# A change to a kernel

A Trainium2 kernel in Tile for eight cores. Each change is traced through the code before it is run; then its result is given, and at the end why.

## The inputs

From the reference program:

~~~python
kernel_name = 'mk_perceiver_d1_seqx_r4_2c4d3d'
~~~

The reference program's inputs, by name, type and shape, before any split over the cores:

~~~text
x: bfloat16 [32, 64, 256]
ctx_1024: bfloat16 [32, 1601, 256]
fside_1x16xSxS2_0: bfloat16 [1, 16, 64, 1601]
L0_xattn_wq: bfloat16 [256, 16, 16]
L0_xattn_bq: bfloat16 [16, 16]
L0_xattn_wk: bfloat16 [256, 16, 16]
L0_xattn_bk: bfloat16 [16, 16]
L0_xattn_wv: bfloat16 [256, 16, 16]
L0_xattn_bv: bfloat16 [16, 16]
L0_xattn_wo: bfloat16 [16, 16, 256]
L0_xattn_bo: bfloat16 [256]
L0_attn_Wq: bfloat16 [256, 2048]
L0_attn_Wk: bfloat16 [256, 256]
L0_attn_Wv: bfloat16 [256, 256]
L0_attn_Wg: bfloat16 [256, 96]
L0_attn_Wo: bfloat16 [2048, 256]
L0_ffn_W_router: bfloat16 [256, 8]
L0_ffn_b_router: bfloat16 [8]
L0_ffn_W1: bfloat16 [8, 256, 1024]
L0_ffn_b1: bfloat16 [8, 1024]
L0_ffn_W2: bfloat16 [8, 1024, 256]
L0_ffn_b2: bfloat16 [8, 256]
~~~

## The kernel

This version passes the check below. Lines that stand in the diff are not repeated here, as marked.

~~~python
# ... lines 1 to 3 stand in the diff
BF = mybir.dt.bfloat16
F32 = mybir.dt.float32
ACT = mybir.ActivationFunctionType
ALU = mybir.AluOpType
AX = mybir.AxisListType
NB = 4
S = 64
D = 256
LK = 1601
# ... lines 13 to 18 stand in the diff
def _constants():
    ident = np.eye(128, dtype=np.float32)
    r = np.arange(128)
    qmask = np.stack([((r % 64) // 16 == hh) * 0.25 for hh in range(4)], 1)
    em = np.stack([((r // 16) % 2 == e) * 1.0 for e in range(2)], 1)
    tail = (r >= 128 - (LK - 1536)).astype(np.float32)[:, None]
    key, b = r % 64, r // 64
    q = np.arange(64)
    cm = np.zeros((128, 2, 64), np.float32)
    for bb in range(2):
        cm[:, bb, :] = (b[:, None] == bb) & (q[None, :] >= key[:, None])
    mean = np.stack([(b == bb) / 64.0 for bb in range(2)], 1)
    sel = np.zeros((128, 2, 2, 128), np.float32)
    for bb in range(2):
        for rr in range(2):
            sel[63 + 64 * bb, bb, rr, 64 * rr : 64 * rr + 64] = 1.0
    cols = np.concatenate([qmask, em, tail], 1).astype(np.float32)
    big = np.concatenate(
        [ident, cm.reshape(128, -1), mean, sel.reshape(128, -1)], 1
    ).astype(ml_dtypes.bfloat16)
    return cols, big
def kernel(tc, ins, outs):
    nc = tc.nc
    PE, ACTE, DVE, POOL, SP = nc.tensor, nc.scalar, nc.vector, nc.gpsimd, nc.sync
    out = outs[0]
    x_d = ins["x"].rearrange("b s d -> (b s) d")
    ctx_d = ins["ctx_1024"]
    bias_d = ins["fside_1x16xSxS2_0"].rearrange("o h q k -> (o h q) k")
# ... lines 47 to 71 stand in the diff
            return t
# ... lines 73 to 150 stand in the diff
            for t in range(2):
                PE.transpose(tp[:, t, :], xn[:, 128 * t : 128 * t + 128], ident)
            r = wp.tile([128, 2, 128], BF, name=name, tag="xnT")
# ... lines 154 to 160 stand in the diff
            xnT = to_T(xn, "xn1T")
            for c in range(2):
                qp = ppt([128, 128])
                for t in range(2):
                    PE.matmul(qp[:], lhsT=wq[:, t, c], rhs=xnT[:, t, :], start=t == 0, stop=t == 1)
                for hh in range(4):
                    DVE.tensor_scalar(
                        Qb[:, c, 2 * h : 2 * h + 2, hh, :],
# ... lines 169 to 184 stand in the diff
                    kp = ppt([128, 512])
                    for t in range(2):
                        PE.matmul(
                            kp[:, :n], lhsT=wk[:, t, c], rhs=cT[:, t, n0 : n0 + n],
# ... lines 189 to 194 stand in the diff
                    for j in range(m):
                        for t in range(2):
                            PE.matmul(
# ... lines 198 to 238 stand in the diff
            DVE.tensor_tensor(tt[:], av[:, 0], rs[:], ALU.mult)
            for a in range(2):
# ... lines 241 to 264 stand in the diff
                    for r in range(2):
                        PE.matmul(kp[64 * r : 64 * r + 64, v, :], lhsT=aWk[:, t, 64 * v : 64 * v + 64],
# ... lines 267 to 272 stand in the diff
            for t in range(2):
                PE.matmul(vp[:, 256:352], lhsT=xT[:, t, :], rhs=aWg[:, t, :], start=t == 0, stop=t == 1)
            Vx = wp.tile([128, 4, 65], BF, name="aVx", tag="aVx")
            DVE.memset(Vx[:, :, 64:65], 1.0)
            DVE.tensor_copy(Vx[:, :, 0:64], vp[:, 0:256].rearrange("p (v d) -> p v d", v=4))
            ez = wp.tile([128, 96], F32, name="ez", tag="ez")
            ACTE.activation(ez[:], vp[:, 256:352], ACT.Exp, scale=-1.0)
            DVE.tensor_scalar(ez[:], ez[:], 1.0, None, ALU.add)
            gt = wp.tile([128, 96], F32, name="gt", tag="gt")
            DVE.reciprocal(gt[:], ez[:])
            g3 = gt[:].rearrange("p (h j) -> p h j", j=3)
            gs = wp.tile([128, 32], F32, name="gs", tag="gs")
# ... lines 285 to 335 stand in the diff
                for r in range(2):
                    PE.matmul(vmp[64 * r : 64 * r + 64, v, :], lhsT=Vx[:, v, 0:64], rhs=meanc,
                              start=True, stop=True)
            gcp = cp_[:, 16:48].rearrange("p (b m) -> p b m", b=2)
            for b in range(2):
                for r in range(2):
                    PE.matmul(gcp[:, b], lhsT=selc[:, b, r, :], rhs=gc[:, :, r],
                              start=r == 0, stop=r == 1)
            vm = wp.tile([128, 4, 2], F32, name="vm", tag="vm")
            DVE.tensor_copy(vm[:], vmp)
            cv = wp.tile([128, 16, 2], F32, name="cv", tag="cv")
            for b in range(2):
# ... lines 348 to 379 stand in the diff
            top = wp.tile([128, 8], F32, name="top", tag="top")
            DVE.max(top[:], lgt[:])
            dl = wp.tile([128, 8], F32, name="dl", tag="dl")
            DVE.tensor_scalar(dl[:], lgt[:], top[:, 0:1], None, ALU.subtract)
            ex = wp.tile([128, 8], F32, name="ex", tag="ex")
            ACTE.activation(ex[:], dl[:], ACT.Exp)
            wm = wp.tile([128, 8], F32, name="wm", tag="wm")
            ws = wp.tile([128, 1], F32, name="ws", tag="ws")
            DVE.scalar_tensor_tensor(wm[:], lgt[:], top[:, 1:2], ex[:], ALU.is_ge, ALU.mult,
                                     accum_out=ws[:])
            wr = wp.tile([128, 1], F32, name="wr", tag="wr")
            DVE.reciprocal(wr[:], ws[:])
# ... lines 392 to 437 stand in the diff
            inc = cc.remote_dma_broadcast_einops(
                every[:], fin[:].rearrange("p h d -> p (h d)"), remote_sem=recv, repeat="R p f -> S p R f")
            cc.wait_inc(recv, inc, acquire=[every[:]])
        out_v = out.rearrange("b s d -> (b s) d").rearrange("(r h p) d -> p r h d", r=8, h=2)
        for h in range(2):
            SP.dma_start(out=out_v[:, :, h, :], in_=every[:].rearrange("p r (h d) -> p r h d", h=2)[:, :, h, :])
~~~

## The check

Each version is built for the chip and then run in the instruction-level simulator with its race detector on. The run must end, and the outputs must be finite and agree with the reference within bounds. A version can fail by a data race, a semaphore race, a deadlock, NaN or inf, wrong values, a read of memory that it has not written, or a refusal by the build. The simulator fills memory that was never written with NaN and refuses most reads of bytes that still belong to an earlier tile. Tile gives a tile its slot at its first write; tiles of one tag take their slots in the order in which the code first writes them, while other ready work may be reordered; a deadlock over slots is found when the kernel is built. The race detector takes semaphore waits and drains, with what follows from them, as order. Queue order serves between TensorE's matmuls and transposes, except in the row-tile case below; on another engine it does not order a compute instruction's write after an earlier compute instruction's read, whatever the distance. It also counts as data races, when nothing orders them, two engines on one PSUM bank and 32-partition quadrant, reads included; two matmuls from different row tiles of one tiling mode into one bank and quadrant; and two Pool instructions in which different Q7 cores both read or both write the same 16 partitions, the cores being counted from each operand's start partition. A wait on an engine's compute instruction covers its earlier compute instructions. Most reads of SBUF or PSUM bytes last written under another tensor's name are refused, padding included.

## Change 1, to the kernel above

~~~diff
--- before.py
+++ after.py
@@ -1,3 +1,4 @@
+import contextlib
 import numpy as np
 import ml_dtypes
 from concourse import bass, mybir
@@ -13,6 +14,8 @@
 NKT = 13
 KEYS0 = [k * 128 for k in range(12)] + [LK - 128]
 EPS = 1e-5
+NRING = 5
+FILL = [2900] * 15 + [3700] * 13
 def input_shard_spec():
     every = ("core_a", "core_b", "hbm")
     return {"x": (every, None, None), "ctx_1024": (every, None, None)}
@@ -47,25 +50,17 @@
     cols_np, big_np = _constants()
     cols_d = nc.inline_tensor(cols_np, name="kc_cols")
     big_d = nc.inline_tensor(big_np, name="kc_big")
-    import contextlib
     with contextlib.ExitStack() as st:
         cp = st.enter_context(tc.sbuf_pool(name="consts", bufs=1))
         wp = st.enter_context(tc.sbuf_pool(name="work", bufs=2))
         lgp = st.enter_context(tc.psum_pool(name="lgp", bufs=2))
         avp = st.enter_context(tc.psum_pool(name="avp", bufs=1))
         pp = st.enter_context(tc.psum_pool(name="pp", bufs=3))
+        st.enter_context(tc.manual_schedule(engines={mybir.EngineType.PE}))
         def ppt(shape, dt=F32):
             return pp.tile(shape, dt, name="pp_t", tag="pp")
-        x_sb = cp.tile([128, 2, D], BF, name="x_sb")
-        SP.dma_start(out=x_sb[:], in_=x_d.rearrange("(h p) d -> p h d", p=128))
-        big = cp.tile([128, big_np.shape[1]], BF, name="big")
-        SP.dma_start(out=big[:], in_=big_d[:, :])
-        cols = cp.tile([128, cols_np.shape[1]], F32, name="cols")
-        SP.dma_start(out=cols[:], in_=cols_d[:, :])
-        ident = big[:, 0:128]
-        cmask = big[:, 128:256].rearrange("p (b q) -> p b q", b=2)
-        meanc = big[:, 256:258]
-        selc = big[:, 258:770].rearrange("p (b r m) -> p b r m", b=2, r=2)
+        def wide(shape, dt=F32):
+            return lgp.tile(shape, dt, name="lg", tag="lg")
         def wload(name, ap, shape, eng=SP):
             t = cp.tile(shape, BF, name=name)
             eng.dma_start(out=t[:], in_=ap)
@@ -73,78 +68,94 @@
         def w2d(n):
             a = ins[n]
             return a.rearrange("d h k -> d (h k)") if len(a.shape) == 3 else a
-        def qk_load(name):
-            t = cp.tile([128, 2, 2, 128], BF, name=name)
-            v = w2d("L0_xattn_" + name).rearrange("(t p) (g c r) -> t c p g r", p=128, g=2, c=2)
-            for i in range(2):
-                for c in range(2):
-                    SP.dma_start(out=t[:, i, c, :].rearrange("p (g r) -> p g r", g=2), in_=v[i, c])
-            return t
-        wk = qk_load("wk")
+        def tpm(n):
+            return w2d(n).rearrange("(t p) m -> p t m", p=128)
         ctxT = {}
         def load_ctx(b):
             t = wp.tile([128, 2, NKT * 128], BF, name="ctxT", tag="ctxT")
             SP.dma_start_transpose(out=t[:, :, 0:1536], in_=ctx_d[b, 0:1536, :])
             SP.dma_start_transpose(out=t[:, :, 1536:1664], in_=ctx_d[b, LK - 128 : LK, :])
             ctxT[b] = t
+        big = cp.tile([128, big_np.shape[1]], BF, name="big")
+        x_sb = cp.tile([128, 2, D], BF, name="x_sb")
+        cols = cp.tile([128, cols_np.shape[1]], F32, name="cols")
+        eb = cp.tile([128, NKT, 1024], BF, name="eb", tag="eb")
+        wk0 = wload("wk0", tpm("L0_xattn_wk"), [128, 2, 256], ACTE)
+        ACTE.dma_start(out=x_sb[:], in_=x_d.rearrange("(h p) d -> p h d", p=128))
         load_ctx(0)
-        wq = qk_load("wq")
-        wv = wload("wv", w2d("L0_xattn_wv").rearrange("(t p) m -> p t m", p=128), [128, 2, 256])
+        ACTE.dma_start(out=big[:], in_=big_d[:, :])
+        wq0 = wload("wq0", tpm("L0_xattn_wq"), [128, 2, 256], ACTE)
+        ACTE.dma_start(out=cols[:], in_=cols_d[:, :])
+        ident = big[:, 0:128]
+        cmask = big[:, 128:256].rearrange("p (b q) -> p b q", b=2)
+        meanc = big[:, 256:258]
+        selc = big[:, 258:770].rearrange("p (b r m) -> p b r m", b=2, r=2)
         stage = cp.tile([70, 128], BF, name="stage")
-        SP.dma_start(out=stage[0:64, :], in_=ins["L0_ffn_b1"].rearrange("e (c p) -> (e c) p", p=128))
+        POOL.dma_start(out=stage[0:64, :], in_=ins["L0_ffn_b1"].rearrange("e (c p) -> (e c) p", p=128))
         for i, n in enumerate(("L0_xattn_bk", "L0_xattn_bq")):
             v = ins[n].rearrange("(g c h) k -> c g (h k)", g=2, c=2)
-            SP.dma_start(
+            POOL.dma_start(
                 out=stage[64 + 2 * i : 66 + 2 * i, :].rearrange("c (g r) -> c g r", g=2), in_=v
             )
-        SP.dma_start(out=stage[68:70, :], in_=ins["L0_xattn_bv"].rearrange("(a h) k -> a (h k)", a=2))
-        eb = cp.tile([128, NKT, 1024], BF, name="eb", tag="eb")
-        for k0 in (0, 384, 768, 1152):
-            SP.dma_start_transpose(
-                out=eb[:, k0 // 128 : k0 // 128 + 3, :], in_=bias_d[:, k0 : k0 + 384]
-            )
-            if k0 == 0:
-                load_ctx(1)
-        SP.dma_start_transpose(out=eb[:, 12:13, :], in_=bias_d[:, LK - 128 : LK])
+        POOL.dma_start(out=stage[68:70, :], in_=ins["L0_xattn_bv"].rearrange("(a h) k -> a (h k)", a=2))
+        wv = wload("wv", tpm("L0_xattn_wv"), [128, 2, 256], POOL)
+        def load_bias(k, n):
+            k0 = KEYS0[k]
+            SP.dma_start_transpose(out=eb[:, k : k + n, :], in_=bias_d[:, k0 : k0 + 128 * n])
+        load_bias(0, 2)
+        load_bias(2, 4)
+        load_ctx(1)
+        load_bias(6, 6)
+        load_bias(12, 1)
         wo = wload("wo", ins["L0_xattn_wo"].rearrange("(a h) k f -> (h k) a f", a=2), [128, 2, 256])
         bo = wload("bo", ins["L0_xattn_bo"].rearrange("(o f) -> o f", o=1), [1, 256])
-        aWk = wload("aWk", ins["L0_attn_Wk"].rearrange("(t p) m -> p t m", p=128), [128, 2, 256])
-        aWv = wload("aWv", ins["L0_attn_Wv"].rearrange("(t p) m -> p t m", p=128), [128, 2, 256])
-        aWg = wload("aWg", ins["L0_attn_Wg"].rearrange("(t p) m -> p t m", p=128), [128, 2, 96])
-        aWq = wload("aWq", ins["L0_attn_Wq"].rearrange("(t p) m -> p t m", p=128), [128, 2, 2048])
+        load_ctx(2)
+        aWk = wload("aWk", tpm("L0_attn_Wk"), [128, 2, 256])
+        aWv = wload("aWv", tpm("L0_attn_Wv"), [128, 2, 256])
+        aWg = wload("aWg", tpm("L0_attn_Wg"), [128, 2, 96])
+        aWq = wload("aWq", tpm("L0_attn_Wq"), [128, 2, 2048])
         aWo = wload("aWo", ins["L0_attn_Wo"].rearrange("(m p) f -> p m f", p=128), [128, 16, 256])
-        fWr = wload("fWr", ins["L0_ffn_W_router"].rearrange("(t p) m -> p t m", p=128), [128, 2, 8])
+        fWr = wload("fWr", tpm("L0_ffn_W_router"), [128, 2, 8])
         fbr = wload("fbr", ins["L0_ffn_b_router"].rearrange("(o f) -> o f", o=1), [1, 8])
         fb2 = wload("fb2", ins["L0_ffn_b2"][:, :], [8, 256])
-        load_ctx(2)
         load_ctx(3)
-        W1 = cp.tile([128, 8, 2, 1024], BF, name="W1")
-        W2 = cp.tile([128, 8, 8, 256], BF, name="W2")
-        w1_v = ins["L0_ffn_W1"].rearrange("e (t p) f -> p e t f", p=128)
-        w2_v = ins["L0_ffn_W2"].rearrange("e (c p) f -> p e c f", p=128)
-        for e in range(0, 8, 2):
-            SP.dma_start(out=W1[:, e : e + 2], in_=w1_v[:, e : e + 2])
-            SP.dma_start(out=W2[:, e : e + 2], in_=w2_v[:, e : e + 2])
+        w1_v = ins["L0_ffn_W1"].rearrange("e (t p) f -> e p t f", p=128)
+        w2_v = ins["L0_ffn_W2"].rearrange("e (c p) f -> e p c f", p=128)
+        Wt = {}
+        def load_expert(key, e):
+            w1 = wp.tile([128, 2, 1024], BF, name="W1", tag="W1", bufs=NRING)
+            w2 = wp.tile([128, 8, 256], BF, name="W2", tag="W2", bufs=NRING)
+            SP.dma_start(out=w1[:], in_=w1_v[e])
+            SP.dma_start(out=w2[:], in_=w2_v[e])
+            Wt[key] = (w1, w2)
+        for e in range(NRING):
+            load_expert((0, e), e)
         ones = cp.tile([128, 128], BF, name="ones")
         DVE.memset(ones[:], 1.0)
-        epsc = cp.tile([128, 1], F32, name="epsc")
-        DVE.memset(epsc[:], EPS)
-        stp = ppt([128, 70], BF)
-        PE.transpose(stp[:], stage[:], ident[0:70, 0:70])
+        epsc = cp.tile([128, 2], F32, name="epsc")
+        DVE.memset(epsc[:, 0:1], EPS)
+        DVE.memset(epsc[:, 1:2], -0.5)
+        wk = cp.tile([128, 2, 2, 128], BF, name="wk")
+        wq = cp.tile([128, 2, 2, 128], BF, name="wq")
+        for dst, src in ((wk, wk0), (wq, wq0)):
+            for t in range(2):
+                DVE.tensor_copy(
+                    dst[:, t].rearrange("p c (g r) -> p c g r", g=2),
+                    src[:, t].rearrange("p (g c r) -> p c g r", g=2, c=2))
         bcol = cp.tile([128, 70], F32, name="bcol")
-        DVE.tensor_copy(bcol[:], stp[:])
         b1c = lambda e, c: bcol[:, e * 8 + c : e * 8 + c + 1]
         bkc = lambda c: bcol[:, 64 + c : 65 + c]
         bqc = lambda c: bcol[:, 66 + c : 67 + c]
         bvc = lambda c: bcol[:, 68 + c : 69 + c]
+        tailm = cols[:, 6:7]
         def layernorm(xt, name):
             stt = wp.tile([128, 6], F32, name=name + "s", tag="ln_s")
             mv = wp.tile([128, 2], F32, name=name + "m", tag="ln_m")
             DVE.bn_stats(stt[:], xt)
             DVE.bn_aggr(mv[:], stt[:])
             ln = wp.tile([128, 2], F32, name=name + "l", tag="ln_l")
-            ACTE.activation(ln[:, 0:1], mv[:, 1:2], ACT.Ln, bias=epsc[:])
-            ACTE.activation(ln[:, 1:2], ln[:, 0:1], ACT.Exp, scale=-0.5)
+            POOL.tensor_tensor(ln[:, 0:1], mv[:, 1:2], epsc[:, 0:1], ALU.add)
+            POOL.tensor_tensor(ln[:, 1:2], ln[:, 0:1], epsc[:, 1:2], ALU.pow)
             return mv[:, 0:1], ln[:, 1:2]
         def to_T(xn, name):
             tp = ppt([128, 2, 128], BF)
@@ -154,7 +165,7 @@
             DVE.tensor_copy(r[:], tp[:])
             return r
         Qb = cp.tile([128, 2, 4, 4, 64], BF, name="Qb")
-        for h in range(2):
+        def queries(h):
             mean, rstd = layernorm(x_sb[:, h, :], "ln1")
             xn = wp.tile([128, D], BF, name="xn1", tag="xn")
             DVE.tensor_scalar(xn[:], x_sb[:, h, :], mean, rstd, ALU.subtract, ALU.mult)
@@ -169,16 +180,17 @@
                         qp[:].rearrange("p (b q) -> p b q", b=2),
                         bqc(c), cols[:, hh : hh + 1], ALU.add, ALU.mult,
                     )
-        tailm = cols[:, 6:7]
         def exp_bias(k):
             ACTE.activation(eb[:, k, :], eb[:, k, :], ACT.Exp)
             if k == NKT - 1:
                 DVE.tensor_scalar(eb[:, k, :], eb[:, k, :], tailm, None, ALU.mult)
-        ctxo = cp.tile([128, 2, NB, 64], BF, name="ctxo")
+        ctxo = cp.tile([128, 2, 2, NB, 64], BF, name="ctxo")
+        KTs, Vs = {}, {}
         def project(b):
             cT = ctxT[b]
-            KT = wp.tile([128, 2, NKT * 128], BF, name="KT", tag="KT")
-            V = wp.tile([128, NKT, 256], BF, name="V", tag="V")
+            KT = wp.tile([128, 2, NKT * 128], BF, name="KT", tag="KT", bufs=3)
+            V = wp.tile([128, NKT, 256], BF, name="V", tag="V", bufs=3)
+            KTs[b], Vs[b] = KT, V
             for n0 in range(0, NKT * 128, 512):
                 n = min(512, NKT * 128 - n0)
                 for c in range(2):
@@ -189,6 +201,7 @@
                             start=t == 0, stop=t == 1,
                         )
                     DVE.tensor_scalar(KT[:, c, n0 : n0 + n], kp[:, :n], bkc(c), None, ALU.add)
+                    yield 2 * n
                 for k in range(n0 // 128, (n0 + n) // 128, 2):
                     m = min(2, NKT - k)
                     vp = ppt([128, 2, 256])
@@ -198,41 +211,50 @@
                                 vp[:, j, :], lhsT=cT[:, t, (k + j) * 128 : (k + j + 1) * 128],
                                 rhs=wv[:, t, :], start=t == 0, stop=t == 1,
                             )
-                    DVE.tensor_copy(V[:, k : k + m, :], vp[:, :m, :])
-            return KT, V
-        def xattn(b, KT, V):
-            av = avp.tile([128, 2, 2, 2, 64], F32, name="av", tag="av")
-            for k in range(NKT):
-                if b == 0:
-                    exp_bias(k)
-                lg = lgp.tile([128, 2, 512], F32, name="lg", tag="lg")
-                for c in range(2):
-                    for g in range(2):
-                        PE.matmul(
-                            lg[:, g, 256 * c : 256 * c + 256],
-                            lhsT=KT[64 * g : 64 * g + 64, c, k * 128 : k * 128 + 128],
-                            rhs=Qb[64 * g : 64 * g + 64, c, b, :, :],
-                            start=True, stop=True,
-                        )
-                E_t = wp.tile([128, 1024], BF, name="E_t", tag="E", bufs=3)
-                ACTE.activation(E_t[:], lg[:].rearrange("p a n -> p (a n)"), ACT.Exp)
-                P_t = E_t[:].rearrange("p (a i n) -> p a i n", a=2, i=4)
-                eng = POOL if k % 4 == 3 else DVE
-                eng.tensor_tensor(E_t[:], E_t[:], eb[:, k, :], ALU.mult)
-                for a in range(2):
-                    for i in range(4):
-                        PE.matmul(
-                            av[32 * i : 32 * i + 32, 0, a],
-                            lhsT=V[:, k, (4 * a + i) * 32 : (4 * a + i) * 32 + 32],
-                            rhs=P_t[:, a, i, :],
-                            start=(k == 0 and a == 0), stop=k == NKT - 1, skip_group_check=True,
-                        )
+                    if (k // 2) % 2:
+                        ACTE.activation(V[:, k : k + m, :], vp[:, :m, :], ACT.Copy)
+                    else:
+                        DVE.tensor_copy(V[:, k : k + m, :], vp[:, :m, :])
+                    yield 512 * m
+        def logits(b, k):
+            KT = KTs[b]
+            lg = wide([128, 2, 512])
+            for c in range(2):
+                for g in range(2):
+                    PE.matmul(
+                        lg[:, g, 256 * c : 256 * c + 256],
+                        lhsT=KT[64 * g : 64 * g + 64, c, k * 128 : k * 128 + 128],
+                        rhs=Qb[64 * g : 64 * g + 64, c, b, :, :],
+                        start=True, stop=True,
+                    )
+            E_t = wp.tile([128, 1024], BF, name="E_t", tag="E", bufs=4)
+            ACTE.activation(E_t[:], lg[:].rearrange("p a n -> p (a n)"), ACT.Exp)
+            eng = POOL if k % 4 == 2 else DVE
+            eng.tensor_tensor(E_t[:], E_t[:], eb[:, k, :], ALU.mult)
+            return E_t
+        avs = {}
+        def weighted(b, k, E_t):
+            V = Vs[b]
+            P_t = E_t[:].rearrange("p (a i n) -> p a i n", a=2, i=4)
+            if k == 0:
+                avs[b] = avp.tile([128, 2, 2, 2, 64], F32, name="av", tag="av")
+            av = avs[b]
+            for a in range(2):
                 for i in range(4):
                     PE.matmul(
-                        av[32 * i : 32 * i + 32, 1],
-                        lhsT=ones[:, 0:32], rhs=P_t[:, :, i, :],
-                        start=False, stop=k == NKT - 1, skip_group_check=True,
+                        av[32 * i : 32 * i + 32, 0, a],
+                        lhsT=V[:, k, (4 * a + i) * 32 : (4 * a + i) * 32 + 32],
+                        rhs=P_t[:, a, i, :],
+                        start=(k == 0 and a == 0), stop=k == NKT - 1, skip_group_check=True,
                     )
+            for i in range(4):
+                PE.matmul(
+                    av[32 * i : 32 * i + 32, 1],
+                    lhsT=ones[:, 0:32], rhs=P_t[:, :, i, :],
+                    start=False, stop=k == NKT - 1, skip_group_check=True,
+                )
+            if k < NKT - 1:
+                return
             rs = wp.tile([128, 2, 2, 64], F32, name="rs", tag="rs", bufs=1)
             DVE.reciprocal(rs[:], av[:, 1])
             tt = wp.tile([128, 2, 2, 64], F32, name="tt", tag="tt", bufs=1)
@@ -241,24 +263,30 @@
                 u = wp.tile([128, 64], F32, name="u", tag="u")
                 DVE.tensor_scalar(u[:], tt[:, a, 1, :], cols[:, 5:6], bvc(a), ALU.mult, ALU.add)
                 DVE.scalar_tensor_tensor(
-                    ctxo[:, a, b, :], tt[:, a, 0, :], cols[:, 4:5], u[:], ALU.mult, ALU.add
+                    u[:], tt[:, a, 0, :], cols[:, 4:5], u[:], ALU.mult, ALU.add
                 )
+                DVE.tensor_copy(ctxo[:, 0, a, b, :], u[:])
+                DVE.tensor_tensor(ctxo[:, 1, a, b, :], u[:], ctxo[:, 0, a, b, :], ALU.subtract)
         x1 = cp.tile([128, 2, D], F32, name="x1")
-        def xout(h):
+        x2 = cp.tile([128, 2, D], F32, name="x2")
+        def attn(h, big_psum):
+            alloc = wide if big_psum else ppt
+            U = 2 if big_psum else 1
             op = ppt([128, 256])
             for a in range(2):
-                PE.matmul(
-                    op[:], lhsT=ctxo[:, a, 2 * h : 2 * h + 2, :].rearrange("p b q -> p (b q)"),
-                    rhs=wo[:, a, :], start=a == 0, stop=False,
-                )
+                for j in range(2):
+                    PE.matmul(
+                        op[:], lhsT=ctxo[:, j, a, 2 * h : 2 * h + 2, :].rearrange("p b q -> p (b q)"),
+                        rhs=wo[:, a, :], start=a == 0 and j == 0, stop=False,
+                    )
             PE.matmul(op[:], lhsT=ones[0:1, :], rhs=bo[:], start=False, stop=True)
             DVE.tensor_tensor(x1[:, h, :], op[:], x_sb[:, h, :], ALU.add)
-        x2 = cp.tile([128, 2, D], F32, name="x2")
-        def attn(h):
             mean, rstd = layernorm(x1[:, h, :], "ln2")
             xn = wp.tile([128, D], BF, name="xn2", tag="xn")
             DVE.tensor_scalar(xn[:], x1[:, h, :], mean, rstd, ALU.subtract, ALU.mult)
+            yield 1280
             xT = to_T(xn, "xn2T")
+            yield 256
             kp = ppt([128, 4, 128])
             for v in range(4):
                 for t in range(2):
@@ -267,6 +295,7 @@
                                   rhs=xT[:, t, :], start=t == 0, stop=t == 1)
             kT = wp.tile([128, 4, 128], BF, name="akT", tag="akT")
             DVE.tensor_copy(kT[:], kp[:])
+            yield 1024
             vp = ppt([128, 512])
             for t in range(2):
                 PE.matmul(vp[:, 0:256], lhsT=xT[:, t, :], rhs=aWv[:, t, :], start=t == 0, stop=t == 1)
@@ -285,51 +314,70 @@
             DVE.tensor_tensor(gs[:], g3[:, :, 1], g3[:, :, 2], ALU.add)
             gc = wp.tile([128, 16, 2], BF, name="gc", tag="gc")
             DVE.tensor_copy(gc[:].rearrange("p m r -> p (m r)"), g3[:, :, 0])
+            yield 700
             qT = wp.tile([128, 16, 128], BF, name="aqT", tag="aqT", bufs=1)
-            for m0 in range(0, 16, 4):
-                qp = ppt([128, 4, 128])
-                for i in range(4):
+            for m0 in range(0, 16, 4 * U):
+                qp = alloc([128, 4 * U, 128])
+                for i in range(4 * U):
                     for t in range(2):
                         PE.matmul(qp[:, i, :], lhsT=aWq[:, t, 128 * (m0 + i) : 128 * (m0 + i) + 128],
                                   rhs=xT[:, t, :], start=t == 0, stop=t == 1)
-                if m0 % 8:
-                    ACTE.activation(qT[:, m0 : m0 + 4, :], qp[:], ACT.Copy, scale=0.125)
-                else:
-                    DVE.tensor_scalar(qT[:, m0 : m0 + 4, :], qp[:], 0.125, None, ALU.mult)
+                for j in range(U):
+                    s_ = slice(m0 + 4 * j, m0 + 4 * j + 4)
+                    if (m0 // 4 + j) % 2:
+                        ACTE.activation(qT[:, s_, :], qp[:, 4 * j : 4 * j + 4], ACT.Copy, scale=0.125)
+                    else:
+                        DVE.tensor_scalar(qT[:, s_, :], qp[:, 4 * j : 4 * j + 4], 0.125, None, ALU.mult)
+                yield 1024 * U
             pT = wp.tile([128, 4, 8, 2, 64], BF, name="apT", tag="apT", bufs=1)
+            def scores(sc, c, r):
+                for v in (2 * c, 2 * c + 1):
+                    for b in range(2):
+                        PE.matmul(
+                            sc[64 * b : 64 * b + 64, 256 * (v % 2) : 256 * (v % 2) + 256],
+                            lhsT=kT[64 * r : 64 * r + 64, v, 64 * b : 64 * b + 64],
+                            rhs=qT[64 * r : 64 * r + 64, 4 * v : 4 * v + 4, 64 * b : 64 * b + 64],
+                            start=True, stop=True,
+                        )
             for c in range(2):
-                for r in range(2):
-                    sc = ppt([128, 512])
-                    for v in (2 * c, 2 * c + 1):
-                        for b in range(2):
-                            PE.matmul(
-                                sc[64 * b : 64 * b + 64, 256 * (v % 2) : 256 * (v % 2) + 256],
-                                lhsT=kT[64 * r : 64 * r + 64, v, 64 * b : 64 * b + 64],
-                                rhs=qT[64 * r : 64 * r + 64, 4 * v : 4 * v + 4, 64 * b : 64 * b + 64],
-                                start=True, stop=True,
-                            )
-                    es = wp.tile([128, 8, 64], BF, name="es", tag="es")
-                    ACTE.activation(es[:].rearrange("p i q -> p (i q)"), sc[:], ACT.Exp)
+                for r0 in range(0, 2, U):
+                    sc = alloc([128, U, 512])
+                    for r in range(U):
+                        scores(sc[:, r], c, r0 + r)
+                    es = wp.tile([128, 8 * U, 64], BF, name="es", tag="es", bufs=1)
+                    ACTE.activation(es[:].rearrange("p i q -> p (i q)"),
+                                    sc[:].rearrange("p u n -> p (u n)"), ACT.Exp)
                     for b in range(2):
                         DVE.tensor_tensor(
-                            pT[:, 2 * c + r, :, b, :], es[:],
-                            cmask[:, b, :].unsqueeze(1).to_broadcast([128, 8, 64]), ALU.mult)
+                            pT[:, 2 * c + r0 : 2 * c + r0 + U, :, b, :],
+                            es[:].rearrange("p (u i) q -> p u i q", u=U),
+                            cmask[:, b, :].unsqueeze(1).unsqueeze(1).to_broadcast([128, U, 8, 64]),
+                            ALU.mult)
+                    yield 600 * U
             on = wp.tile([128, 32, 64], BF, name="aon", tag="aon", bufs=1)
-            for n0 in range(0, 32, 7):
-                m = min(7, 32 - n0)
-                ap = ppt([128, 7, 65])
-                for j in range(m):
+            n0 = 0
+            while n0 < 32:
+                ap = alloc([128, U, 512])
+                m_all = min(7 * U, 32 - n0)
+                for j in range(m_all):
                     v, i, r = (n0 + j) // 8, (n0 + j) % 8 // 2, (n0 + j) % 2
                     PE.matmul(
-                        ap[:, j, :],
+                        ap[:, j // 7, 65 * (j % 7) : 65 * (j % 7) + 65],
                         lhsT=pT[:, v // 2 * 2 + r, 4 * (v % 2) + i].rearrange("p b q -> p (b q)"),
                         rhs=Vx[:, v, :], start=True, stop=True)
-                f = wp.tile([128, 7], F32, name="af", tag="af")
-                DVE.reciprocal(f[:, :m], ap[:, :m, 64])
-                DVE.tensor_tensor(f[:, :m], f[:, :m], gs[:, n0 : n0 + m], ALU.mult)
-                DVE.tensor_tensor(
-                    on[:, n0 : n0 + m, :], ap[:, :m, 0:64],
-                    f[:, :m].unsqueeze(2).to_broadcast([128, m, 64]), ALU.mult)
+                for u in range(U):
+                    m = min(7, 32 - n0 - 7 * u)
+                    if m <= 0:
+                        continue
+                    av_ = ap[:, u, 0 : 65 * m].rearrange("p (j d) -> p j d", d=65)
+                    f = wp.tile([128, 7], F32, name="af", tag="af")
+                    DVE.reciprocal(f[:, :m], av_[:, :, 64])
+                    DVE.tensor_tensor(f[:, :m], f[:, :m], gs[:, n0 + 7 * u : n0 + 7 * u + m], ALU.mult)
+                    DVE.tensor_tensor(
+                        on[:, n0 + 7 * u : n0 + 7 * u + m, :], av_[:, :, 0:64],
+                        f[:, :m].unsqueeze(2).to_broadcast([128, m, 64]), ALU.mult)
+                n0 += 7 * U
+                yield 460 * U
             cp_ = ppt([128, 64])
             vmp = cp_[:, 0:8].rearrange("p (v b) -> p v b", v=4)
             for v in range(4):
@@ -348,32 +396,46 @@
                 DVE.tensor_tensor(cv[:, :, b].rearrange("p (v i) -> p v i", v=4),
                                   gcp[:, b].rearrange("p (v i) -> p v i", v=4),
                                   vm[:, :, b : b + 1].to_broadcast([128, 4, 4]), ALU.mult)
-            oT = wp.tile([128, 16, 128], BF, name="aoT", tag="aqT", bufs=1)
+            yield 600
+            oT = wp.tile([128, 16, 128], BF, name="aoT", tag="aoT", bufs=1)
             for n0 in (0, 8):
-                tp = ppt([128, 8, 128], BF)
+                tp = alloc([128, 8, 128], BF)
                 for j in range(8):
                     n = 2 * (n0 + j)
                     PE.transpose(tp[:, j, :], on[:, n : n + 2, :].rearrange("p a d -> p (a d)"), ident)
                 if n0:
-                    ACTE.activation(oT[:, n0 : n0 + 8, :], tp[:], ACT.Copy)
+                    ACTE.activation(oT[:, n0 : n0 + 8, :], tp[:, 0:8], ACT.Copy)
                 else:
-                    DVE.tensor_copy(oT[:, n0 : n0 + 8, :], tp[:])
+                    DVE.tensor_copy(oT[:, n0 : n0 + 8, :], tp[:, 0:8])
                 oe = oT[:, n0 : n0 + 8, :].rearrange("p n (b q) -> p n b q", b=2)[:, :, :, 63]
                 DVE.tensor_tensor(oe, oe, cv[:, n0 : n0 + 8, :], ALU.add)
+                yield 1024
             op = ppt([128, 256])
-            for n in range(16):
-                PE.matmul(op[:], lhsT=oT[:, n, :], rhs=aWo[:, n, :],
-                          start=n == 0, stop=n == 15)
+            for n0 in (0, 8):
+                for n in range(n0, n0 + 8):
+                    PE.matmul(op[:], lhsT=oT[:, n, :], rhs=aWo[:, n, :],
+                              start=n == 0, stop=n == 15)
+                yield 2048
             DVE.tensor_tensor(x2[:, h, :], op[:], x1[:, h, :], ALU.add)
         fin = cp.tile([128, 2, D], BF, name="fin")
-        def ffn(h):
+        def ffn(h, big_psum, experts):
+            alloc = wide if big_psum else ppt
+            U = 2 if big_psum else 1
             mean, rstd = layernorm(x2[:, h, :], "ln3")
-            xn = wp.tile([128, D], BF, name="xn3", tag="xn")
+            xn = wp.tile([128, D], F32, name="xn3", tag="xn3", bufs=1)
             DVE.tensor_scalar(xn[:], x2[:, h, :], mean, rstd, ALU.subtract, ALU.mult)
-            xT = to_T(xn, "xn3T")
+            xh = wp.tile([128, D], BF, name="xn3h", tag="xn")
+            DVE.tensor_copy(xh[:], xn[:])
+            xl = wp.tile([128, D], BF, name="xn3l", tag="xnl", bufs=1)
+            DVE.tensor_tensor(xl[:], xn[:], xh[:], ALU.subtract)
+            yield 0
+            xT = to_T(xh, "xn3T")
+            xTl = to_T(xl, "xn3Tl")
+            yield 512
             rp = ppt([128, 8])
-            for t in range(2):
-                PE.matmul(rp[:], lhsT=xT[:, t, :], rhs=fWr[:, t, :], start=t == 0, stop=False)
+            for j, xx in enumerate((xT, xTl)):
+                for t in range(2):
+                    PE.matmul(rp[:], lhsT=xx[:, t, :], rhs=fWr[:, t, :], start=t == 0 and j == 0, stop=False)
             PE.matmul(rp[:], lhsT=ones[0:1, :], rhs=fbr[:], start=False, stop=True)
             lgt = wp.tile([128, 8], F32, name="lgt", tag="lgt")
             DVE.tensor_copy(lgt[:], rp[:])
@@ -392,46 +454,120 @@
             DVE.tensor_scalar(wm[:], wm[:], wr[:], None, ALU.mult)
             wb = wp.tile([128, 8], BF, name="wb", tag="wb")
             DVE.tensor_copy(wb[:], wm[:])
-            wtp = ppt([8, 128], BF)
-            PE.transpose(wtp[:], wb[:], ident)
-            wT = wp.tile([8, 128], BF, name="wT", tag="wT")
-            DVE.tensor_copy(wT[:], wtp[:])
-            b2p = ppt([128, 256])
-            PE.matmul(b2p[:], lhsT=wT[:], rhs=fb2[:], start=True, stop=True)
-            acc = wp.tile([128, D], F32, name="acc0", tag="acc")
-            DVE.tensor_tensor(acc[:], b2p[:], x2[:, h, :], ALU.add)
-            for e in range(8):
+            state = {"acc": x2[:, h, :]}
+            def accumulate(yp, scal, last):
+                if last:
+                    dst = fin[:, h, :]
+                else:
+                    t = wp.tile([128, D], F32, name="acc", tag="acc")
+                    dst = t[:]
+                if scal is None:
+                    DVE.tensor_tensor(dst, yp[:], state["acc"], ALU.add)
+                else:
+                    DVE.scalar_tensor_tensor(dst, yp[:], scal, state["acc"], ALU.mult, ALU.add)
+                state["acc"] = dst
+            def second(e, hT, last):
+                w2 = Wt[(h, e)][1]
+                yp = ppt([128, 256])
+                for c in range(8):
+                    PE.matmul(yp[:], lhsT=hT[:, c, :], rhs=w2[:, c, :], start=c == 0, stop=c == 7)
+                accumulate(yp, wm[:, e : e + 1], last)
+            prev = None
+            for n, e in enumerate(experts):
+                w1 = Wt[(h, e)][0]
                 hT = wp.tile([128, 8, 128], BF, name="hT", tag="hT")
-                for c0 in (0, 4):
-                    hp = ppt([128, 4, 128])
-                    for c in range(4):
+                for c0 in range(0, 8, 4 * U):
+                    hp = alloc([128, 4 * U, 128])
+                    for c in range(4 * U):
                         for t in range(2):
                             PE.matmul(
-                                hp[:, c, :], lhsT=W1[:, e, t, (c0 + c) * 128 : (c0 + c + 1) * 128],
+                                hp[:, c, :], lhsT=w1[:, t, (c0 + c) * 128 : (c0 + c + 1) * 128],
                                 rhs=xT[:, t, :], start=t == 0, stop=t == 1)
                         if c % 2:
                             ACTE.activation(hT[:, c0 + c, :], hp[:, c, :], ACT.Relu, bias=b1c(e, c0 + c))
                         else:
                             DVE.tensor_scalar(hT[:, c0 + c, :], hp[:, c, :], b1c(e, c0 + c), 0.0,
                                               ALU.add, ALU.max)
-                yp = ppt([128, 256])
-                for c in range(8):
-                    PE.matmul(yp[:], lhsT=hT[:, c, :], rhs=W2[:, e, c, :], start=c == 0, stop=c == 7)
-                if e < 7:
-                    acc2 = wp.tile([128, D], F32, name="acc1", tag="acc")
-                    dst = acc2[:]
-                else:
-                    acc2, dst = None, fin[:, h, :]
-                DVE.scalar_tensor_tensor(dst, yp[:], wm[:, e : e + 1], acc[:], ALU.mult, ALU.add)
-                acc = acc2
-        for h in range(2):
-            for b in (2 * h, 2 * h + 1):
-                KT, V = project(b)
-                xattn(b, KT, V)
-            xout(h)
-            attn(h)
-        for h in range(2):
-            ffn(h)
+                    yield 1024 * U
+                if n == 1:
+                    wtp = ppt([8, 128], BF)
+                    PE.transpose(wtp[:], wb[:], ident)
+                    wT = wp.tile([8, 128], BF, name="wT", tag="wT")
+                    DVE.tensor_copy(wT[:], wtp[:])
+                if n == 2:
+                    b2p = ppt([128, 256])
+                    PE.matmul(b2p[:], lhsT=wT[:], rhs=fb2[:], start=True, stop=True)
+                    accumulate(b2p, None, False)
+                if prev is not None:
+                    second(*prev, False)
+                    yield 2048
+                prev = (e, hT)
+                nxt = NEXT_LOAD.get((h, n))
+                if nxt is not None:
+                    load_expert(*nxt)
+            second(*prev, True)
+            yield 2048
+        def drain(g):
+            for _ in g:
+                pass
+        def pull(g, cols_):
+            got = 0
+            while g is not None and got < cols_:
+                n = next(g, None)
+                if n is None:
+                    return False
+                got += n
+            return True
+        def constants():
+            stp = ppt([128, 70], BF)
+            PE.transpose(stp[:], stage[:], ident[0:70, 0:70])
+            DVE.tensor_copy(bcol[:], stp[:])
+        constants()
+        queries(0)
+        p0 = project(0)
+        pull(p0, 2048)
+        queries(1)
+        NEXT_LOAD = {}
+        for n in range(8):
+            nx = n + NRING - 1
+            if n >= 1 and nx < 8:
+                NEXT_LOAD[(0, n)] = ((0, nx), nx)
+        order1 = [(i + 8 - NRING) % 8 for i in range(8)]
+        def chain(*gs):
+            for g in gs:
+                yield from g()
+        fill_a = chain(lambda: project(1), lambda: project(2), lambda: project(3))
+        fill_b = chain(lambda: attn(0, False), lambda: ffn(0, False, list(range(8))))
+        steps = []
+        for b in range(NB):
+            for k0 in range(0, NKT, 2):
+                steps.append((b, list(range(k0, min(NKT, k0 + 2)))))
+        for k in range(2):
+            exp_bias(k)
+        drain(p0)
+        pend = None
+        for s_, (b, ks) in enumerate(steps):
+            Es = [(b, k, logits(b, k)) for k in ks]
+            if b == 0:
+                for k in ks:
+                    if k + 2 < NKT:
+                        exp_bias(k + 2)
+            if pend:
+                for p in pend:
+                    weighted(*p)
+            pend = Es
+            if s_ == 15:
+                drain(fill_a)
+            pull(fill_a if s_ < 15 else fill_b, FILL[s_])
+        for p in pend:
+            weighted(*p)
+        drain(fill_b)
+        for e in range(8):
+            Wt[(1, e)] = Wt[(0, e)]
+        drain(attn(1, True))
+        for n in range(8 - NRING):
+            NEXT_LOAD[(1, n + 1)] = ((1, n), n)
+        drain(ffn(1, True, order1))
         every = cp.tile([128, 8, 2 * D], BF, name="every", tag="eb")
         with tc.collective(replica_groups=[list(range(8))], shared_outs=[every[:]], sems=1) as cc:
             (recv,) = cc.sems
~~~

### Trace

1. The diff, hunk by hunk.
   - Imports and `NRING`, `FILL`: `FILL` has 15 + 13 = 28 entries.
   - Pools: the same three PSUM pools, PE placed under `manual_schedule`, and a `wide` helper on lgp tag lg.
   - Loads: moved between SP, ACTE and POOL. wk and wq are loaded plainly as wk0 and wq0 and permuted by DVE. W1 and W2 become rings of 5.
   - Layernorm: Ln/Exp are replaced by POOL add and pow. `bcol` is now written in `constants()`.
   - project, xattn, attn and ffn become generators, with `U` = 1 (pp) or 2 (lg). KT and V get 3 slots, E gets 4.
   - ctxo and the router input gain a high and a low bf16 part.
   - Driver: 28 steps interleave attention with `fill_a` and `fill_b`.

2. PSUM. lgp holds 2 tiles of 4 KiB, which is 4 banks. avp holds 512 fp32, 1 bank. pp holds 3 banks. The sum is 8. The widest new tiles, `alloc([128, 8, 128])` and `alloc([128, U, 512])` with U = 2, are 4 KiB in fp32. With U = 1 they are one bank. It fits exactly.

3. SBUF, in bytes per partition, each tile rounded up to 32.
   - consts: big 1568, x_sb 1024, cols 32, eb (shared with every) 26624, wk0+wq0 2048, stage 256, wv 1024, wo 1024, bo 512, aWk+aWv 2048, aWg 384, aWq 8192, aWo 8192, fWr 32, fbr 32, fb2 512, ones 256, epsc 32, wk+wq 2048, bcol 288, Qb 4096, ctxo 2048, x1+x2 4096, fin 1024. Sum 67392.
   - work: ctxT 13312, KT 19968, V 19968, W1+W2 40960, ln 192, xn 1024, xnT 1024, E 8192, rs+tt 2048, u 512, akT 2048, aVx 1088, ez+gt 1536, gs+gc 384, aqT 4096, apT 8192, es 2048, aon 4096, af 64, vm+cv 320, aoT 4096, xn3 1024, xnl 512, eight router tags 512, acc 2048, hT 4096, wT 512. Sum 143872.
   - Total 211264. The Trainium skill's SBUF page gives about 208 KiB usable. The margin is about 1,500 bytes: tight, but inside.

4. Is anything read before it is written? `constants()` transposes all 70 rows of `stage`: 0:64, 64:66, 66:68 and 68:70 are each written by a POOL DMA. It runs before `queries(0)` uses `bqc`. `epsc` has both columns set by memset. For wk, source column (g c r) goes to `dst[:, t]` at (c, g, r), the layout the old strided DMA made. eb slices 0–1, 2–5, 6–11 and 12 cover all 13. `exp_bias(0)` and `(1)` precede the loop, and step 0 issues 2 and 3. Step 5 issues 12, before `logits(0, 12)` at step 6.

5. Does project keep ahead of logits? One project yields 4·1664 + 512·13 = 13312. Project 1 is needed at step 7, after 7 pulls ≥ 20300. Project 2 is needed at step 14, after ≥ 40600 against 26624. All three total 39936, below 15·2900 = 43500, so the drain at step 15 finds nothing. Every KTs and Vs key exists in time.

6. Could the fixed PE order deadlock on slots? Project 3 takes the KT and V slots of b = 0. It starts no earlier than cumulative 26624. Each pull overshoots its 2900 by less than 1024, and 1024 is the usual unit, so a pull costs at most about 3840. Project 3 could then begin in pull 7, at step 6 at the earliest, while `weighted(0, 12)` is issued at step 7. This needs an actual count.

7. The count: yields per project are 1024 six times over three full blocks for KT and six for V, then a tail block n = 128 giving 256, 256, 512. A pull stops at the first sum ≥ 2900, normally three yields, 3072. Project 1 is 12 yields of 1024 plus three tail yields. Pulls 1–4 take 12288. Pull 5 takes 256+256+512 and two of 1024, 3072. Project 2 has ten left: pulls 6, 7, 8 take nine. Pull 9 takes the last 1024, the tail 1024, and then one of project 3. That is step 8, after `weighted(0, 12)` at step 7. The KT slot is free in program order, and V's slot too.

8. ctxT has 2 slots. `load_ctx(2)` waits for project 0, whose wk0, wv and stage come on other queues or earlier. `load_ctx(3)` waits for project 1, whose context and bias precede `load_ctx(2)` on SP. No wait runs backward.

9. E: two pending tiles plus two new make 4. `weighted` of the pending pair follows the new logits, so a fifth tile comes only after release. hT: `second(*prev)` runs after hT(n), so two slots suffice. attn holds `op` across yields, but no other pp tile is taken meanwhile, since fill_a is exhausted.

10. Weight ring. At n = 1, 2, 3 experts 5, 6, 7 load after `second` of 0, 1, 2. The ring ends holding 3–7. `order1` is 3,4,5,6,7,0,1,2. Reloads of 0, 1, 2 at n = 1, 2, 3 follow `second` of 3, 4, 5, and `Wt[(1, n)]` is replaced before use at positions 5–7. No stale tile is read.

11. Is ctxo ready for `attn(0)` at step 15? `weighted(1, 12)` is issued at step 14. Yes.

12. Row tiles: `scores(sc[:, r], ...)` uses row tile r into bank r when U = 2, and a separate pp tile when U = 1. logits keeps g in its own bank. The skill's collision between row tiles of one bank is avoided; an ACT read separates reuse. `ap` packs 7·65 = 455 fp32 per bank. For n0 = 28 with U = 2, `m <= 0` skips u = 1.

13. Legality: POOL touches only SBUF in `ln` and the E multiply, and both rstd operands lie on the same partitions. Pow on POOL is not covered by the Trainium skill; its base, variance plus 1e-5, is positive. The mask multiply has three free dimensions. DVE outputs read one PSUM tensor each.

14. Values: `op` adds four ctxo products under one start; `rp` likewise adds high and low. `b2p` is added once at n = 2, and `last` writes fin. Bits in `av` are cleared per quadrant only at k = 0, a = 0. Results become more precise, not different.

15. Forecast: no failure follows from the printed lines. The riskiest access is the W ring reload, closed by `second(*prev, False)` standing before `load_expert(*nxt)`. The remaining doubt is the SBUF margin of about 1,500 bytes and the builder's acceptance of POOL pow.

Verdict before the run: it passes the check (chance of passing: 82 in 100).

### Result

The version passed the check.

## Why change 1 passed

A near version read memory that it had not written, or went out of bounds:

~~~text
concourse.bass_interp.WorkerFailure: Worker process crashed during simulation: 1 (exit code 1), 2 (exit code 1), 3 (exit code 1), 4 (exit code 1), 5 (exit code 1), 6 (exit code 1), 7 (exit code 1), 8 (exit code 1)
Worker 1 raised RuntimeError: Attempt to read data for sbuf tensor ctxo_198 (id: 44) accessed memory that's partially uninitialized
(The other workers' errors are in this exception's `raised`, and on stderr.)
~~~

From that version to this one:

~~~diff
--- before.py
+++ after.py
@@ -16,5 +16,5 @@
 EPS = 1e-5
 NRING = 5
-FILL = [1500] * 7 + [2000] * 7 + [4200] * 14
+FILL = [2900] * 15 + [3700] * 13
 def input_shard_spec():
     every = ("core_a", "core_b", "hbm")
@@ -202,5 +202,5 @@
                         )
                     DVE.tensor_scalar(KT[:, c, n0 : n0 + n], kp[:, :n], bkc(c), None, ALU.add)
-                    yield n
+                    yield 2 * n
                 for k in range(n0 // 128, (n0 + n) // 128, 2):
                     m = min(2, NKT - k)
@@ -216,5 +216,5 @@
                     else:
                         DVE.tensor_copy(V[:, k : k + m, :], vp[:, :m, :])
-                    yield 256 * m
+                    yield 512 * m
         def logits(b, k):
             KT = KTs[b]
@@ -537,6 +537,6 @@
             for g in gs:
                 yield from g()
-        fill = chain(lambda: project(1), lambda: project(2), lambda: project(3),
-                     lambda: attn(0, False), lambda: ffn(0, False, list(range(8))))
+        fill_a = chain(lambda: project(1), lambda: project(2), lambda: project(3))
+        fill_b = chain(lambda: attn(0, False), lambda: ffn(0, False, list(range(8))))
         steps = []
         for b in range(NB):
@@ -557,9 +557,10 @@
                     weighted(*p)
             pend = Es
-            if FILL[s_]:
-                pull(fill, FILL[s_])
+            if s_ == 15:
+                drain(fill_a)
+            pull(fill_a if s_ < 15 else fill_b, FILL[s_])
         for p in pend:
             weighted(*p)
-        drain(fill)
+        drain(fill_b)
         for e in range(8):
             Wt[(1, e)] = Wt[(0, e)]
~~~

The passing kernel's easiest break is `attn(0, False)` running ahead of its input. It reads `ctxo[:, j, a, 0:2, :]`, and batch 1's part is written only by `weighted(1, 12)`. Each batch has 7 steps, so `logits(1, 12)` comes in step 13 and its `weighted` in step 14, before that step's pull. The line `pull(fill_a if s_ < 15 else fill_b, FILL[s_])` keeps `fill_b`, which opens with `attn(0, False)`, out until step 15, after that write in the code.

The near version had one chain, `project(1)` to `project(3)` and then `attn`. With `yield n` and `yield 256 * m` a project counts 2·1664 + 256·13 = 6656, three 19968. Its pulls sum to at least 7·1500 + 5·2000 = 20500 by step 11, so `attn`'s first matmuls were emitted by then, three steps before `weighted(1, 12)`. Batch 0 had been written and batch 1 had not, which fits "ctxo_198 ... partially uninitialized" (the message names the tensor; besides `attn`'s matmuls only the `ALU.subtract` line in `weighted` reads it, and that line follows its own write).

The deciding rule comes from the code and the language: Tile orders a read only after writes traced before it, so a read emitted first gets no wait on the write that follows it. The message shows the result.

On a chip. No chip run of this version is shown, and a pass in the simulator leaves that open.

The trace in hindsight. The forecast was right. Step 11 decided it: `weighted(1, 12)` at step 14, `attn(0)` from step 15; it named the real risk in a line, though step 15 called the W ring the riskiest access. Step 1 is false in one point: `xattn` did not become a generator but was split into the plain functions `logits` and `weighted`, and only `attn` and `ffn` take `U`. No later conclusion rests on it. Recounted: 67392 + 143872 = 211264 bytes, inside the about 208 KiB; three projects 39936 against 15·2900 = 43500; pull 9 (step 8) opens project 3. The pass settles, for the build and simulator only, two open doubts of step 15: the SBUF margin and `ALU.pow` on POOL.

To carry over. Where generators interleave one stage's instructions with another's by budgets, check for each consumer that the step emitting its last producer comes before the first pull that can reach the consumer.
